# A change to a kernel

A Trainium2 kernel in raw Bass. Each change is traced through the code before it is run; then its result is given, and at the end why.

## The inputs

From the reference program:

~~~python
kernel_name = 'mk_prb_d2_jaxref_r4_2d0a06'
~~~

The reference program's inputs, by name, type and shape:

~~~text
L0_attn_seq_embeddings: float32 [8, 1024, 256]
L0_attn_in_proj_w: float32 [1024, 256]
L0_attn_conv_w: float32 [512, 1, 4]
L0_attn_conv_b: float32 [512]
L0_attn_x_proj_w: float32 [96, 512]
L0_attn_dt_proj_w: float32 [512, 64]
L0_attn_dt_proj_b: float32 [512]
L0_attn_A_log: float32 [512, 16]
L0_attn_D: float32 [512]
L0_attn_out_proj_w: float32 [256, 512]
L0_attn_ffn_w1: float32 [1024, 256]
L0_attn_ffn_b1: float32 [1024]
L0_attn_ffn_w2: float32 [256, 1024]
L0_attn_ffn_b2: float32 [256]
L0_ffn_scores: float32 [1024, 8]
L0_ffn_expert_weights: float32 [1024, 2]
L0_ffn_top_experts: int32 [1024, 2]
L0_ffn_w1: float32 [256, 2048]
L0_ffn_w2: float32 [2048, 256]
L1_attn_qkv_w: float32 [256, 768]
L1_attn_qkv_b: float32 [768]
L1_attn_w1_write: float32 [256, 64]
L1_attn_w2_write: float32 [256, 64]
L1_attn_w1_read: float32 [256, 64]
L1_attn_w2_read: float32 [256, 64]
L1_attn_memv_w: float32 [256, 256]
L1_attn_memv_b: float32 [256]
L1_attn_memg_w: float32 [256, 16]
L1_attn_memg_b: float32 [16]
L1_attn_mem_scale: float32 [16]
L1_attn_out_w: float32 [256, 256]
L1_attn_out_b: float32 [256]
L1_attn_J: float32 [6, 6]
L1_attn_decays: float32 [16]
L1_ffn_W1: float32 [1024, 256]
L1_ffn_b1: float32 [1024]
L1_ffn_W2: float32 [256, 1024]
L1_ffn_b2: float32 [256]
L1_ffn_scale: float32 []
~~~

## The kernel

This version passes the check below. Parts that the changes do not touch are left out, as marked.

~~~python
from contextlib import ExitStack
import concourse.bass as bass
from concourse import mybir
F32 = mybir.dt.float32
F32R = mybir.dt.float32r
BF16 = mybir.dt.bfloat16
ALU = mybir.AluOpType
ACT = mybir.ActivationFunctionType
AX_X = mybir.AxisListType.X
P = 128
B, S, D = 8, 1024, 256
NT = S // P
KD = D // P
HALF = 512
NC = S // HALF
TC = HALF // P
DI, NS, DTR, NCONV = 512, 16, 64, 4
MI = DI // P
FF = 1024
MF = FF // P
ME = 2048 // P
H, DH, NG = 16, 16, 8
# ... lines 23 to 28 left out
FCH = 3
# ... lines 30 to 32 left out
FR = 7 * H
EPS = 1e-5
MOE_PASSES = NC * (ME // MF)
# ... lines 36 to 41 left out
    at, out = 0, {}
# ... lines 43 to 50 left out
def ring_plan(units, orders=None):
    plan, owner, turn = {}, {}, {"a": {}, "v": {}}
    for name, _, drainers in units if orders is None else ():
# ... lines 54 to 63 left out
        for bank in banks:
# ... lines 65 to 67 left out
        for bank in banks:
            owner[bank] = mine
        assert name not in plan
        plan[name] = (banks, n + 1, need, mine)
    return plan
def moe_part(v):
# ... lines 74 to 80 stand in the diff
STEPS = ND * NS * MD
# ... lines 82 to 102 left out
def piece_of(j, e, u, d):
    n = u - sum(m + 1 < u for m in POOL_STATES)
    return ((j * ND + e) * (NS + 1 - len(POOL_STATES)) + n) * MD + d
def side_units(i):
# ... lines 107 to 135 left out
    if p_on:
        out += [("h", p, m) for m in range(6, MF)]
    return out
# ... lines 139 to 145 stand in the diff
        at = max(at, float(i * STEPS))
        for unit in side_units(i):
# ... lines 148 to 154 left out
LATE = {"p": 0.2, "a": 0.18, "v": 0.16, "g": 0.12, "s": 0.06}
# ... lines 156 to 164 stand in the diff
    tasks, before = {}, {}
    def add(engine, unit, length, tick, *after, late=None):
        kind = (engine, unit[0])
        tasks[(engine,) + unit] = (length, tick, [a for a in after + (before.get(kind),) if a],
                                    LATE[engine] if late is None else late)
        before[kind] = (engine,) + unit
    def only(condition, name):
        return name if condition else None
    for q in range(NH * ND):
        j, e = q // ND, q % ND
        at = q * NS * MD
# ... lines 176 to 180 left out
        for n in range(NS):
# ... lines 182 to 193 left out
            for d in range(MD):
# ... lines 195 to 208 left out
                if not by_pool(n):
                    full_ring = piece - d + 1 - W_SLOTS
# ... lines 211 to 217 stand in the diff
    for c, k in [(1, k) for k in range(KD)]:
        add("p", ("xt", 0, c, k), LENGTH0["xt"], 2 + k, ("a", "norm", 0, NT - 1))
        add("a", ("xt", 0, c, k), EMPTY0["xt"], 2 + k, ("p", "xt", 0, c, k))
# ... lines 221 to 224 left out
    for v in range(MOE_PASSES):
        r, c = moe_part(v)
        at = MOE_FROM + MOE_STEPS * v
# ... lines 228 to 236 left out
        for name, done in ((("expert_up",), ("p", "mh", NC - 1, MF - 1)), (("expert_down",), ("p", "mo", NC - 1, TC - 1))):
            if v == NC - 1:
                add("s", name, 0.6, at + MOE_STEPS / 2, done, late=9.0)
        for name, done in ((("up",), ("p", "mh", MOE_PASSES - 1, MF - 1)), (("down",), ("p", "mo", MOE_PASSES - 1, TC - 1)),
# ... lines 241 to 246 stand in the diff
            "xt": lambda: [("a", "norm", j, TC * unit[2] + TC - 1), ("p", "res", NC * (j - 1) + unit[2], TC - 1),
                           ("p", "xm", NC * (j - 1) + unit[2], MI - 1),
                           only(j == 1, ("p", "mh", MOE_PASSES - NC + unit[2], MF - 1))],
# ... lines 250 to 259 left out
            "mu": lambda: [("v", "gather", j)],
            "var": lambda: [("a", "square", j)]}[kind]()
        empties = {
# ... lines 263 to 268 stand in the diff
            "var": lambda: [("a", "centre", j - 1)]}.get(kind, list)()
        add("p", unit, LENGTH0[kind], start + LEAD0["side"], *after)
# ... lines 271 to 278 left out
        elif kind == "dl" and last == MI - 1:
            add("a", ("soft", j), 4.4, start + 2, ("a",) + unit)
# ... lines 281 to 296 stand in the diff
    for b in range(B):
        at = (b * NC - 2) * STEPS + 30
# ... lines 299 to 310 left out
    for name, (length, tick, after, late) in tasks.items():
# ... lines 312 to 328 left out
    out, at = [], 0
    for one in unit:
# ... lines 331 to 334 left out
    plan, at, out = {}, 0, []
    for g in range(PAIRS):
        for n, unit in enumerate(EXP_UNITS):
# ... lines 338 to 347 left out
EXPS_AT = exps_plan()
def exps_of(g, jt, ch):
    for n, unit in enumerate(EXP_UNITS):
        for one, off, width in places(unit, exp_width)[0]:
            if one == (jt, ch):
                at, both, _ = EXPS_AT[g, n]
# ... lines 354 to 356 left out
WIDE_BANKS = ([4, 5], [6, 7], [0, 1])
# ... lines 358 to 364 stand in the diff
           "wo": 0.61, "mt": 0.25, "ot": 0.96}
# ... lines 366 to 373 left out
def layer1_tasks():
    tasks, before, place = {}, {}, {}
    def add(engine, unit, length, tick, *after, late=None):
        kind = (engine, unit[0])
        tasks[(engine,) + unit] = (length, tick, [a for a in after + (before.get(kind),) if a],
                                    LATE[engine] if late is None else late)
        before[kind] = (engine,) + unit
    def spread(units, first, span):
        total, at = sum(LENGTH[u[0]] for u in units), 0.0
# ... lines 383 to 385 left out
    def dense(unit, *after, a=(), v=()):
        kind = unit[0]
        add("p", unit, LENGTH[kind], place[unit], *after)
        if kind in EMPTY_A:
            add("a", unit, EMPTY_A[kind], place[unit], ("p",) + unit, *a)
        if kind in EMPTY_V:
            add("v", unit, EMPTY_V[kind], place[unit], (("a" if kind in ("xt", "qk", "pa", "pb") else "p"),) + unit, *v)
# ... lines 393 to 404 left out
        for n, unit in enumerate(MAX_UNITS):
# ... lines 406 to 414 left out
        for n, unit in enumerate(EXP_UNITS):
# ... lines 416 to 434 left out
        spread(tiles("xt", b) + [("qk", 2 * b, i, c) for i in range(2) for c in range(NC)], first, SPANS["early"])
        spread([u for c in range(NC) for u in
                [(kind, b, t) for t in range(TC * c, TC * (c + 1)) for kind in ("pa", "pb")] + [("lt", b, c), ("jw", b, c)]
                + [(kind, b, c, ch) for ch in range(FCH) for kind in ("fw", "fr")] + [("ms", b, c, i) for i in range(2)]],
               first, SPANS["late"])
        spread([("qk", 2 * b + 1, i, c) for i in range(2) for c in range(NC)], first, SPANS["second"])
        spread([(kind, b, r) for kind in ("e1", "e2") for r in range(4)]
               + [u for q in range(-1, NQ) for u in [("f1", b, q + 1, i) for i in range(MF // 2) if q + 1 < NQ]
                  + [("o", b, q, t) for t in range(TQ) if q >= 0]],
               first, SPANS["mlp"])
        spread(tiles("zt", b) + [("wo", b, i) for i in range(NT // 2)], first + ROW, SPANS["close"])
    for b in range(B):
# ... lines 447 to 457 left out
        for i in range(2):
            add("s", ("rows", b, i), 3.3, start - 8, ("v", "split", b), ("p", "e2", b - 1, 3) if b else None,
                late=3.0)
        for c, k in [u[2:] for u in tiles("xt", b)]:
# ... lines 462 to 465 left out
        for c in range(NC):
            for t in range(TC * c, TC * (c + 1)):
# ... lines 468 to 476 stand in the diff
            add("v", ("square", b, c), 1.86, at, ("v", "lines", b, TC * c + TC - 1),
                ("g", "feat_w", n // NC, n % NC) if n >= 0 else None)
# ... lines 479 to 495 left out
        for kind in ("e1", "e2"):
            for r in range(4):
                dense((kind, b, r), ("s", "rows", b, 1), ("p", "ms", b, NC - 1, 1), v=[("s", "up1" if kind == "e1" else "down1", b)])
        at = place["e1", b, 0]
# ... lines 500 to 519 left out
    return tasks
# ... lines 521 to 527 stand in the diff
    if unit[1] in ("sm", "st"):
# ... lines 529 to 538 left out
        part = max(1e-9, min((window + 1) * WINDOW - now, length / pace))
# ... lines 540 to 559 left out
    for name, (_, _, after, _) in tasks.items():
# ... lines 561 to 565 left out
    free, orders, banks = {e: 0.0 for e in "pavgs"}, {e: [] for e in "pavgs"}, {}
# ... lines 567 to 569 left out
    for _ in tasks:
# ... lines 571 to 596 left out
        start, _, name = best
        length, _, _, late = tasks[name]
        end, e, unit = start + length, name[0], name[1:]
# ... lines 600 to 611 left out
        elif e in "av" and unit in banks:
# ... lines 613 to 618 left out
        for one in followers[name]:
# ... lines 620 to 627 left out
def all_tasks():
    tasks, late = layer0_tasks(), layer1_tasks()
    last, scanned = NH - 1, ("v", "gate", NH * ND - 1)
# ... lines 631 to 641 left out
    more = {("s", "fetch", 0): rows_read, ("g", "clear", 0): [scanned], ("g", "clear", 5): [("s", "keep", B - 1)],
            ("a", "split", 0): [("g", "clear", 0)], ("p", "xt", 0, 0, 0): [scanned],
            ("p", "qk", 0, 0, 0): [("s", "early")], ("p", "pa", 0, 0): [("s", "early")],
            ("a", "pa", 0, 0): [("a", "m", last, KD - 1)], ("p", "pb", 0, 0): [("v", "zeros")], ("a", "xt", 0, 0, 0): [("v", "zeros")],
            ("s", "stack", 0): [("g", "clear", 3)], ("v", "sm", 0, 0): [("a", "later"), ("g", "clear", 1)],
            ("p", "pv", 0, 0): [("g", "clear", 4)], ("v", "square", 0, 0): [("v", "o", last, TC - 1)],
            ("s", "resid", 0): [("s", "keep", B - 1)], ("s", "weights"): [("s", "keep", B - 1)], ("p", "wo", 0, 0): [("s", "weights")],
            ("s", "up1", 0): [("v", "o", last, TC - 1)],
            ("v", "pa", 1, 0): [("g", "clear", 5)], ("v", "pb", 1, 0): [("s", "keep", B - 1)]}
    for name, (length, tick, after, wait) in late.items():
        mine = [a[:1] + ("L1",) + a[1:] if a in late and a not in rows_read else a for a in after + more.get(name, [])
                if a in late or a in tasks]
# ... lines 654 to 670 left out
    for unit in PE_ORDER:
        if unit in BANKS:
            out.append((unit, BANKS[unit], ("a" if unit in by_act else "") + ("v" if unit in by_dve else "")))
    return out
PLAN = ring_plan(bank_units(), {"a": prelude_units() + ACT_ORDER, "v": DVE_ORDER})
L0_PLAN = {unit: entry for unit, entry in PLAN.items() if unit[0] != "L1"}
L1_PLAN = {unit[1:]: entry for unit, entry in PLAN.items() if unit[0] == "L1"}
def build(nc, x_in, w_in, p_in, moe1_in, moe2_in, resid, out):
    ctx = ExitStack()
    with ctx:
        def sb(name, shape, dt=F32, where=ctx):
            return where.enter_context(nc.sbuf_tensor(name, shape, dt))
        def sem(name):
            return ctx.enter_context(nc.semaphore(name))
# ... lines 685 to 689 left out
        def place(at, *buffers):
            views = []
            for name, shape, *dt in buffers:
                views.append(nc.alloc_sbuf_tensor_at(name, shape, dt[0] if dt else F32, offset=at))
                n = 4
                for extent in shape[1:]:
                    n *= extent
                at += -(-n // 32) * 32
            assert at <= arena_end, (at, arena_end)
            return views + [at]
        def param(name):
            a, b = P_AT[name]
            return p_all[:, a:b]
        ident = param("ident")
# ... lines 704 to 714 left out
        gate1, raw_at = place(tail_at, ("gate1", [P, TC, DI]))
# ... lines 716 to 726 stand in the diff
        vals_cols = NT * H * VC1 + VP - VC1
# ... lines 728 to 733 left out
        OUT_AT = W_AT["out"][0]
        ln1_stats, ln1_mv, ln1_rstd, xn1, xT_hi, rows, later, w_hi, xT_lo, w_lo, body_at = place(
# ... lines 736 to 744 left out
        w_raw, _ = place(body_at - -(-4 * (OUT_AT - L0_COLS) // 32) * 32, ("w_raw", [P, OUT_AT - L0_COLS]))
# ... lines 746 to 753 stand in the diff
        g1_raw, _ = place(body_at + 4 * KD * FF, ("g1_raw", [P, KD, FF]))
        g1_hi, g1_lo, g2, h_at = place(body_at, ("g1_hi", [P, KD, FF], F32R), ("g1_lo", [P, KD, FF], F32R), ("g2", [P, MF, D]))
        h1, h1_end = place(h_at, ("h1", [P, 2, MF, QUARTER]))
        x_row, z1, vals1, zT, w_out, _ = place(
            max(late_at, h1_end), ("x_row", [P, NT, D]), ("z1", [P, NT, D]), ("vals1", [P, vals_cols]), ("zT", [P, KD, S]),
            ("w_out", [P, KD, D]))
        xT, z, vals = (xT_hi, xT_lo), (z0, z1), (vals0, vals1)
        square, _ = place(lines_at, ("square", [P, TC, 2 * H, 6]))
        prod = xn1[0:FR, 0:FCH * HALF // D, :].rearrange("p a d -> p (a d)").rearrange("p (c n) -> p c n", c=FCH)
        stacks = nc.dram_tensor("stacks", (2 * B, 2, P, 3, S), F32, kind="Internal").ap()
        ps = ctx.enter_context(nc.psum_tensor("ps", [P, 8, 512], F32))
        def acc_tile(tt):
            return ps[:, tt // 2, (tt % 2) * D:(tt % 2 + 1) * D]
        def state_bank(k):
            return ps[:, DECAY_BANKS[k % len(DECAY_BANKS)], :]
        def of_pair(tile, e):
            return tile[:, e * MD * P:(e + 1) * MD * P]
        params_in = sem("params_in")
        params_more_in = sem("params_more_in")
        weights_in = sem("weights_in")
        mlp0_up_in = sem("mlp0_up_in")
# ... lines 775 to 789 left out
        x0_stored = sem("x0_stored")
        x_fetched = sem("x_fetched")
        x_again = sem("x_again")
        x_kept = sem("x_kept")
# ... lines 794 to 818 left out
        held_added = sem("held_added")
# ... lines 820 to 826 stand in the diff
        row_root = sem("row_root")
# ... lines 828 to 836 left out
        setup1_v = sem("setup1_v")
# ... lines 838 to 845 left out
        ring_filled = sem("ring_filled")
        drained_a = sem("drained_a")
        drained_v = sem("drained_v")
# ... lines 849 to 851 left out
        resid_in = sem("resid_in")
# ... lines 853 to 858 stand in the diff
        lines_done = sem("lines_done")
# ... lines 860 to 883 left out
        def claim(plan, unit):
            banks, _, need, _ = plan[unit]
# ... lines 886 to 890 left out
        def full(eng, plan, unit):
            banks, ready, _, _ = plan[unit]
            eng.wait_ge(ring_filled, ready)
            return ps[:, banks[0]:banks[-1] + 1, :].rearrange("p b n -> p (b n)")
        def drained(eng, plan, unit, who):
            eng.wait_ge(drained_a if who == "a" else drained_v, plan[unit][3][who])
# ... lines 897 to 916 left out
        def parts_done(b, part=1):
# ... lines 918 to 927 left out
        def tokens(t, n=P, shift=1):
            return slice(shift + t * P, shift + t * P + n)
# ... lines 930 to 941 left out
        def _(sp):
# ... lines 943 to 1027 left out
            def attention_task(task):
# ... lines 1029 to 1032 left out
                elif kind == "weights":
                    sp.wait_ge(x_kept, 16 * B)
                    sp.dma_start(w_out[:, :, :], w_in[:, OUT_AT:MLP1_AT].rearrange("p (k n) -> p k n", k=KD)).then_inc(out_in, 16)
                elif kind in ("up1", "down1"):
                    if n == 0:
                        drained(sp, L0_PLAN, ("o", NH - 1, TC - 1), "v")
                    full(sp, plan, ("ms", n, NC - 1, 1))
                    if kind == "up1":
                        sp.dma_start(g1_raw[:, :, :], w_in[:, MLP1_AT:MLP1_AT + KD * FF]
                                     .rearrange("p (k n) -> p k n", k=KD)).then_inc(mlp1_up_in, 16)
# ... lines 1043 to 1045 left out
                elif kind == "fetch":
                    sp.wait_ge(x_kept, 16 * (n + 1))
# ... lines 1048 to 1095 left out
                elif kind == "resid":
                    if n:
                        sp.wait_ge(out_left, 16 * (NT // 2) * n)
# ... lines 1099 to 1104 stand in the diff
                    sp.dma_start(out[n, 2 * i * P:(2 * i + 2) * P, :].rearrange("(t p) d -> p t d", p=P),
# ... lines 1106 to 1114 left out
        def _(pe):
            mm, tp = nc.tensor.matmul, nc.tensor.transpose
            def side(unit):
# ... lines 1118 to 1172 left out
                elif kind == "o":
# ... lines 1174 to 1178 left out
                    pe.wait_ge(mlp0_down_in, 16)
# ... lines 1180 to 1185 stand in the diff
                    drained(pe, L0_PLAN, ("xt", 0, c, KD - 1), "a")
# ... lines 1187 to 1304 left out
            def dense(unit):
                kind, b = unit[0], unit[1]
                three = [(k, by, of) for k in range(KD) for by, of in ((0, 0), (0, 1), (1, 0))]
                if unit == ("xt", 0, 0, 0):
                    pe.wait_ge(y_gated, TC * NH * ND)
                elif unit == ("qk", 0, 0, 0):
# ... lines 1311 to 1318 stand in the diff
                    pe.wait_ge(xn_done, NT * b + TC * (c + 1))
                    for tt in range(TC):
                        last = tp(bank[:, tt * P:(tt + 1) * P], xn1[:, TC * c + tt, k * P:(k + 1) * P], ident)
                elif kind == "qk":
                    group, i, c = unit[1:]
                    b, g, w = group // 2, group % 2, weight_parts("qk")
                    drained(pe, plan, ("xt", b, c, KD - 1), "v")
# ... lines 1326 to 1328 left out
                elif kind == "pa":
                    t, w = unit[2], weight_parts("ta")
                    drained(pe, plan, ("xt", b, t // TC, KD - 1), "v")
                    for n, (k, by, of) in enumerate(three):
                        last = mm(bank[:, 0:464], xT[of][:, k, tokens(t)], w[by][:, k, :], start=(n == 0),
                                  stop=(n == len(three) - 1))
# ... lines 1335 to 1345 stand in the diff
                    for tt in range(TC):
                        last = tp(bank[0:6 * H, tt * P:(tt + 1) * P],
                                  lines[:, c, tt, 0:H, :].rearrange("p h j -> p (h j)"), ident)
                elif kind == "jw":
                    drained(pe, plan, ("lt", b, unit[2]), "a")
# ... lines 1351 to 1359 left out
                elif kind == "ms":
                    c, i = unit[2:]
                    pe.wait_ge(prod_summed, (FCH - 1) * (NC * b + c + 1))
                    for j in range(2):
                        tt = 2 * i + j
# ... lines 1365 to 1417 left out
        def _(act):
            def f(out_, in_, func, **kw):
                return nc.scalar.activation(out_, in_, func, **kw)
# ... lines 1421 to 1433 left out
            def drain(unit):
# ... lines 1435 to 1465 left out
                elif kind == "dl":
# ... lines 1467 to 1470 left out
                    f(delta[j % 2][:, m, :], bank, ACT.Identity, bias=param("dtb")[:, m:m + 1]).then_inc(drained_a, 1)
                elif kind == "yt":
# ... lines 1473 to 1481 stand in the diff
            def task_of(task):
                kind, j = task[0], task[1]
                if kind == "silu_x":
                    drained(act, L0_PLAN, ("cv", j, MI - 1), "a")
# ... lines 1486 to 1519 left out
                elif kind == "square":
                    act.wait_ge(row_apart, j + 1)
                    f(row_q[:, 1:2], row_q[:, 4:5], ACT.Identity, scale=row_q[:, 4:5], bias=row_mv[:, 1:2]).then_inc(row_square, 1)
                elif kind == "shift":
                    drained(act, L0_PLAN, ("mu", j), "v")
                    act.wait_ge(row_inverse, j + 1)
                    f(row_q[:, 2:3], row_q[:, 0:1], ACT.Copy, scale=row_q[:, 3:4]).then_inc(row_shift, 1)
                elif kind == "norm":
# ... lines 1528 to 1533 stand in the diff
# ... lines 1534 to 1565 left out
            def attention_task(task):
# ... lines 1567 to 1570 left out
                elif kind == "st":
# ... lines 1572 to 1575 left out
                    f(exps[:, at:at + width].rearrange("p (i n) -> p i n", i=2), both, ACT.Exp,
                      scale=float(DH) ** -0.5).then_inc(drained_a, 1)
# ... lines 1578 to 1588 left out
                elif kind == "deviation":
                    act.wait_ge(ln_var, n + 1)
                    act.wait_ge(xn_done, NT * n)
                    f(ln1_rstd[:, :], ln1_mv[:, :, 1], ACT.Sqrt, bias=eps).then_inc(ln_sqrt, 1)
                elif kind == "split":
# ... lines 1594 to 1597 left out
                    f(split_hi, xn1[0:2 * NT + 2, 0, :], ACT.Copy).then_inc(split_done, 1)
# ... lines 1599 to 1605 stand in the diff
                    own = part_of_weights(n)
                    f(w_hi[:, own], w_raw[:, own], ACT.Copy).then_inc(weights_hi, 1)
                elif kind == "above":
# ... lines 1609 to 1611 left out
                    f(g1_hi[:, :, at], g1_raw[:, :, at], ACT.Copy).then_inc(g1_above, 1)
                elif kind == "qk":
# ... lines 1614 to 1618 left out
                    f(parts[:, c, 0, :], bank, ACT.Identity, bias=param("qkb")[:, col:col + 1]).then_inc(drained_a, 1)
                elif kind == "pa":
                    t = task[2]
# ... lines 1622 to 1631 stand in the diff
                elif kind == "lt":
                    f(linesT[:, :], full(act, plan, task)[0:6 * H, :], ACT.Copy).then_inc(drained_a, 1)
                elif kind == "jw":
                    f(jlines[:, :, :, :].rearrange("p t h j -> p (t h j)"), full(act, plan, task)[:, 0:TC * 6 * H],
                      ACT.Copy).then_inc(drained_a, 1)
# ... lines 1637 to 1651 left out
                elif kind == "f1":
                    q, bank = task[2], full(act, plan, task)
                    for j in range(2):
                        m = 2 * task[3] + j
                        last = f(h1[:, q % 2, m, :], bank[:, j * QUARTER:(j + 1) * QUARTER], ACT.Identity,
                                 bias=param("gb1")[:, m:m + 1])
# ... lines 1658 to 1671 left out
        def _(dve):
# ... lines 1673 to 1676 left out
            def row_task(task):
# ... lines 1678 to 1697 left out
                elif kind == "mo":
# ... lines 1699 to 1701 left out
                    if r:
                        drained(dve, L0_PLAN, ("mo", task[1] - NC, tt), "v")
                    else:
                        dve.wait_ge(setup_v, 1)
# ... lines 1706 to 1729 stand in the diff
                elif kind == "mu":
                    bank = full(dve, L0_PLAN, task)
# ... lines 1732 to 1734 left out
                    V.tensor_tensor(row_q[:, 4:5], row_mv[:, 0:1], bank[:, 0:1], ALU.subtract).then_inc(row_apart, 1)
                    V.tensor_scalar(row_q[:, 0:1], bank[:, 0:1], -1.0, None, ALU.mult).then_inc(drained_v, 1)
# ... lines 1737 to 1754 left out
            def weigh(k):
# ... lines 1756 to 1762 left out
                V.tensor_tensor(heavy[:, piece % W_SLOTS, :], c_wide[:, g % C_SLOTS, :], state_bank(k),
                                ALU.mult).then_inc(weighed, 1)
            def gate_pair(j, e):
# ... lines 1766 to 1774 stand in the diff
                dve.wait_ge(driven, g + 1)
# ... lines 1776 to 1785 left out
            scale, rate, rates = param("scale"), param("decay")[0:FR, :], param("ew")[0:FR, 0:FCH]
# ... lines 1787 to 1823 left out
            def attention_task(task):
# ... lines 1825 to 1827 left out
                elif kind == "zeros":
# ... lines 1829 to 1836 stand in the diff
                    for t in (2 * task[2], 2 * task[2] + 1):
                        V.bn_stats(ln1_stats[:, t, :], xn1[:, t, :]).then_inc(stats_seen, 1)
# ... lines 1839 to 1944 left out
                elif kind == "e1":
# ... lines 1946 to 1948 left out
                    V.scalar_tensor_tensor(own, full(dve, plan, task).rearrange("p (k n) -> p k n", k=KD), scale, own,
                                           ALU.mult, ALU.add).then_inc(drained_v, 1)
                elif kind == "e2":
# ... lines 1952 to 1954 left out
                    own = g2[:, :, at].rearrange("p (q e) n -> p q e n", e=2)
# ... lines 1956 to 1962 stand in the diff
                    bank = full(dve, plan, task)
                    dve.wait_ge(biased, b + 1)
                    V.tensor_tensor(x_row[:, t, :], bank[:, 0:D], x_row[:, t, :], ALU.add).then_inc(drained_v, 1)
# ... lines 1966 to 1984 left out
        def _(pool):
# ... lines 1986 to 2037 left out
            def attention_task(task):
                kind, n = task[0], task[1]
                if kind == "clear":
# ... lines 2041 to 2049 left out
                    else:
                        if n == 5:
                            pool.wait_ge(x_kept, 16 * B)
                        one = vals[n - 4]
# ... lines 2054 to 2056 left out
                elif kind == "select":
                    drained(pool, plan, ("st",) + task[1:], "a")
                    for jt, ch in EXP_UNITS[task[2]]:
                        at, apart, off, _ = exps_of(n, jt, ch)
# ... lines 2061 to 2079 left out
                        .then_inc(z_done, 1)
# ... lines 2081 to 2086 stand in the diff
                    right = pt2[:, t % TC, :].rearrange("p (l i) -> p l i", i=4)
                    G.tensor_tensor(outer[:, t % 2], left.unsqueeze(3).broadcast_to([P, 2 * H, 4, 4]),
                                    right.unsqueeze(2).broadcast_to([P, 2 * H, 4, 4]), ALU.mult).then_inc(outer_done, 1)
                elif kind == "sum":
                    c, ch = task[2:]
                    drained(pool, plan, ("fr", n, c, ch), "v")
# ... lines 2093 to 2186 left out
~~~

## The check

Each version is built for the chip and then run in the instruction-level simulator with its race detector on. The run must end, and the outputs must be finite and agree with the reference within bounds. A version can fail by a data race, a semaphore race, a deadlock, NaN or inf, wrong values, a read of memory that it has not written, or a refusal by the build. The simulator fills memory that was never written with NaN and refuses most reads of bytes that still belong to an earlier tile.

## Change 1, to the kernel above

~~~diff
--- before.py
+++ after.py
@@ -74,7 +74,7 @@
     return v // NC, v % NC
 def prelude_units():
     return ([("xt", 0, 0, k) for k in range(KD)] + [("xm", 0, m) for m in range(MI)] + [("cv", 0, m) for m in range(MI)]
-            + [("res", 0, t) for t in range(2)] + [("xd", 0)] + [("dl", 0, m) for m in range(MI)])
+            + [("res", 0, t) for t in range(2)] + [("bias", 0), ("xd", 0)] + [("dl", 0, m) for m in range(MI)])
 NH = B * NC
 ND = 2
 MD = MI // ND
@@ -139,7 +139,7 @@
 PASSES = {"xt": 0.55, "xm": 2, "cv": 4, "yt": 0.55, "res": 2, "m": 4, "xd": 4, "h": 2, "dl": 1, "o": 4.5,
           "mu": 0.2, "var": 0.2}
 PER_STEP = 1.42
-DRAINS = {"o": "v", "mu": "v", "var": "v"}
+DRAINS = {"o": "a", "mu": "v", "var": "v"}
 def side_times():
     at, out = 0.0, []
     for i in range(NH + 2):
@@ -156,9 +156,9 @@
 TO_POOL = 0.09
 OWN = {"p": 0.0, "a": 0.13, "v": 0.13, "g": 0.04}
 LENGTH0 = {"xt": 0.44, "xm": 1.72, "cv": 3.44, "res": 1.72, "xd": 3.46, "dl": 1.05, "yt": 0.44, "m": 3.46, "h": 1.72,
-           "o": 3.68, "mu": 0.2, "var": 0.2, "mh": 1.72, "mo": 3.46}
+           "o": 3.68, "mu": 0.2, "var": 0.2, "mh": 1.72, "mo": 3.46, "fix": 1.6}
 EMPTY0 = {"xt": 0.48, "xm": 0.49, "cv": 0.58, "res": 0.49, "xd": 0.48, "dl": 0.59, "yt": 0.48, "m": 0.48, "h": 0.58,
-          "o": 0.33, "mu": 0.14, "var": 0.1, "mh": 0.49, "mo": 0.38}
+          "o": 0.36, "mu": 0.14, "var": 0.1, "mh": 0.49, "mo": 0.38}
 MOE_FROM, MOE_STEPS = 0, 32
 LEAD0 = {"side": 12, "add": 2}
 def layer0_tasks():
@@ -211,7 +211,7 @@
                     add("v", ("weigh", k), 0.59, k + 1.5, ("v", "scan", k), ("s", "c", g),
                         only(full_ring >= 0, ("p", "add", full_ring)))
                     add("p", ("add", piece), 0.44, k + LEAD0["add"], ("v", "weigh", k))
-        add("v", ("gate", q), 1.32, at + NS * MD + 0.7, ("p", "add", piece_of(j, e + 1, 0, 0) - 1),
+        add("v", ("gate", q), 1.15, at + NS * MD + 0.7, ("p", "add", piece_of(j, e + 1, 0, 0) - 1),
             ("p", "held", q, POOL_STATES[-1]), ("a", "silu_g", j))
     for t in range(TC, NT):
         add("a", ("norm", 0, t), 0.49, t - TC - 2)
@@ -241,6 +241,9 @@
                            (("first",), ("v", "mo", MOE_PASSES - 1, TC - 1))):
             if v == MOE_PASSES - 1:
                 add("s", name, 0.6, at + MOE_STEPS / 2, done, late=9.0)
+    at = MOE_FROM + MOE_STEPS * MOE_PASSES
+    add("p", ("fix", 0), LENGTH0["fix"], at, ("s", "up"))
+    add("v", ("fix", 0), 0.15, at, ("p", "fix", 0))
     for unit, start, _ in side_times():
         kind, j, last = unit[0], unit[1], unit[-1]
         after = {
@@ -263,6 +266,7 @@
             "cv": lambda: [("a", "skip", ND * (j - 1) - 1, MD - 1), ("g", "du", j - 2, ND - 1)],
             "xd": lambda: [("s", "rows", j - 1)],
             "dl": lambda: [("g", "du", j - 2, ND - 1), ("a", "decay", STEPS * (j - 1) - 1)],
+            "h": lambda: [("v", "fix", 0)] if j == 0 else [],
             "yt": lambda: [("a", "xm", min((j + 2) // NC * NC, (B - 1) * NC), MI - 1)],
             "o": lambda: [("s", "keep", j // NC - 1) if j else ("s", "first")] if j % NC == 0 and last == 0 else [],
             "mu": lambda: [("a", "square", j - 1), ("a", "shift", j - 1)],
@@ -281,16 +285,16 @@
         elif kind == "h" and last == MF - 1:
             add("a", ("gelu", j), 6.1, start + 2, ("a",) + unit)
         elif kind == "o":
-            add("v", ("spread", j, last), 0.335, start + 3, ("v",) + unit, ("v", "gather", j // NC - 1))
+            add("v", unit, 0.335, start, ("p",) + unit, ("v", "gather", j // NC - 1))
             if j % NC == NC - 1 and last == TC - 1:
-                add("v", ("gather", j // NC), 0.2, start + 4, ("v", "spread", j, last), ("a", "square", j // NC - 1))
+                add("v", ("gather", j // NC), 0.2, start + 4, ("v",) + unit, ("a", "square", j // NC - 1))
         elif kind == "mu":
             add("a", ("square", j), 0.25, start + 3, ("v",) + unit)
         elif kind == "var":
             add("a", ("deviation", j), 2.8, start + 4, ("v",) + unit)
             add("v", ("inverse", j), 0.2, start + 4, ("a", "deviation", j))
             add("a", ("shift", j), 0.25, start + 4, ("v", "inverse", j))
-            add("a", ("centre", j), 1.9, start + 5, ("a", "shift", j))
+            add("a", ("centre", j), 1.9, start + 5, ("a", "shift", j), ("a", "o", NC * j + NC - 1, TC - 1))
             for i in range(TC):
                 add("g", ("join", j, i), 1.23, start + 8, ("a", "centre", j), ("s", "again", j))
             add("s", ("keep", j), 0.5, start + 9, ("g", "join", j, TC - 1), late=5.5)
@@ -358,7 +362,7 @@
 DENSE_BANKS = ([3], [0], [1], [4], [5], [6], [7])
 PARTNER = {0: 1, 1: 0, 4: 5, 5: 4, 6: 7, 7: 6}
 PV_BANK = 2
-LENGTH = {"xt": 0.44, "qk": 1.40, "pa": 1.28, "pb": 1.40, "lt": 0.44, "jw": 0.89, "fw": 0.44, "fr": 0.44, "ms": 0.44,
+LENGTH = {"xt": 0.44, "qk": 1.40, "pa": 1.28, "pb": 0.92, "lt": 0.44, "jw": 0.89, "fw": 0.44, "fr": 0.44, "ms": 0.44,
           "zt": 0.44, "wo": 1.72, "e1": 0.23, "e2": 0.23, "f1": 1.46, "o": 3.44}
 EMPTY_A = {"xt": 0.48, "qk": 0.59, "pa": 0.33, "pb": 0.13, "lt": 0.5, "jw": 0.44, "zt": 0.49, "f1": 0.73, "mt": 0.25}
 EMPTY_V = {"xt": 0.6, "qk": 0.66, "pa": 0.42, "pb": 0.34, "fw": 1.36, "fr": 0.67, "ms": 0.11, "e1": 0.66, "e2": 0.66, "o": 0.34,
@@ -468,9 +472,14 @@
                 n = NT * b + t
                 dense(("pa", b, t), ("v", "xt", b, t // TC, KD - 1), ("v", "weights_lo", 1), ("p", "o", b - 1, NQ - 1, TQ - 1) if b else None,
                       ("v", "gate", b - 1, NC - 1) if b else None, ("p", "zt", b - 2, NC - 1, KD - 1) if b > 1 else None,
-                      a=[("g", "outer", (n - TC) // NT, (n - TC) % NT)] if n >= TC else [])
-                dense(("pb", b, t), ("p", "pa", b, t))
-                add("g", ("outer", b, t), 1.05, place["pb", b, t], ("a", "pb", b, t),
+                      a=([("g", "outer", (n - TC) // NT, (n - TC) % NT)] if n >= TC else []) + ([("s", "shift", b - 1, NC - 1)] if b and t == 0 else []))
+                dense(("pb", b, t), ("p", "pa", b, t), a=[("s", "shift", b - 1, NC - 1)] if b else [])
+                if t % TC == TC - 1:
+                    add("s", ("shift", b, c), 0.8, place["pb", b, t], ("a", "pb", b, t),
+                        ("g", "outer", (n - TC) // NT, (n - TC) % NT) if n >= TC else None, late=2.2)
+            for t in range(TC * c, TC * (c + 1)):
+                n = NT * b + t
+                add("g", ("outer", b, t), 1.05, place["pb", b, t], ("s", "shift", b, c),
                     ("v", "lines", (n - 2) // NT, (n - 2) % NT) if n >= 2 else None)
                 add("v", ("lines", b, t), 0.6, place["pb", b, t], ("g", "outer", b, t))
             at, n = place["lt", b, c], NC * b + c - 1
@@ -521,7 +530,7 @@
 WINDOW, LOW = 3.413, 0.44
 ACTIVE0 = {"add": 1.2, "held": 1.2, "xt": 1.2, "yt": 1.2, "dl": 0.5, "mu": 0.0, "var": 0.0}
 ACTIVE = {"xt": 1.2, "zt": 1.2, "lt": 1.1, "fw": 1.1, "fr": 1.1, "ot": 1.2, "mt": 1.2, "jw": 0.72, "ms": 0.24, "e1": 0.03, "e2": 0.03,
-          "pb": 0.62, "f1": 0.92}
+          "f1": 0.92}
 def active_of(unit, length):
     if unit[0] != "L1":
         return ACTIVE0.get(unit[0], 1.0)
@@ -716,11 +725,11 @@
         raw, w_up0, mT, w_down0, h0_at = place(
             raw_at, ("raw", [P, MI, NCONV - 1 + HALF]), ("w_up0", [P, KD, FF]), ("mT", [P, KD, HALF]),
             ("w_down0", [P, MF, D]))
-        (h0, neg_a, ew_sum, ln_stats, ln_mv, ln_rstd, ln_shift, row_stats, row_mv, row_q, carry, tail, mix, x_row0, ln_minus, _) = place(
+        (h0, neg_a, ew_sum, ln_stats, ln_mv, ln_rstd, ln_shift, row_stats, row_mv, row_q, carry, tail, mix, x_row0, ln_minus, late_bias, _) = place(
             h0_at, ("h0", [P, MF, HALF]), ("neg_a", [P, MI * NS]), ("ew_sum", [P, NT]), ("ln_stats", [P, NT, 6]),
             ("ln_mv", [P, NT, 2]), ("ln_rstd", [P, NT]), ("ln_shift", [P, NT]), ("row_stats", [P, NT, 6]),
             ("row_mv", [P, 2]), ("row_q", [P, 8]), ("carry", [P, ND, NS, MD]), ("tail", [P, MI, NCONV - 1]),
-            ("mix", [P, NT, D]), ("x_row0", [P, NT, D]), ("ln_minus", [P, NT]))
+            ("mix", [P, NT, D]), ("x_row0", [P, NT, D]), ("ln_minus", [P, NT]), ("late_bias", [P, KD]))
         yT, _ = place(raw_at, ("yT", [P, MI, HALF]))
         xm, delta, gate = (xm0, xm1), (delta0, delta1), (gate0, gate1)
         bc_dram = nc.dram_tensor("bc_dram", (NH, NS, 2, HALF), F32, kind="Internal").ap()
@@ -746,8 +755,8 @@
         split_hi, split_lo = rows[0:2 * NT + 2, 0, :], rows[96:98 + 2 * NT, 0, :]
         neg_hi, neg_lo = rows[32:32 + 2 * NT, 0, 0:P], rows[32:32 + 2 * NT, 0, P:]
         zero_rows = rows[80:82, 0, :]
-        pt1, pt2, outer, lines, norm, feat_w, feat_r, gsum, lines_at = place(
-            body_at, ("pt1", [P, TC, 2 * 4 * H]), ("pt2", [P, TC, 2 * 4 * H]), ("outer", [P, 2, 2 * H, 4, 4]),
+        pt1, pt2, ahead, outer, lines, norm, feat_w, feat_r, gsum, lines_at = place(
+            body_at, ("pt1", [P, TC, 2 * 4 * H]), ("pt2", [P, TC, 2 * 4 * H]), ("ahead", [P, NT + 1, 64]), ("outer", [P, 2, 2 * H, 4, 4]),
             ("lines", [P, 2, TC, 2 * H, 6]), ("norm", [P, TC * 2 * H]), ("feat_w", [P, TC, NPQ * H]),
             ("feat_r", [P, TC, NPQ * H]), ("gsum", [FR, FCH, 1 + HALF]))
         linesT, jlines, late_at = place(lines_at, ("linesT", [6 * H, HALF]), ("jlines", [P, TC, H, 6]))
@@ -820,7 +829,6 @@
         y_gated = sem("y_gated")
         gelu_done = sem("gelu_done")
         tile_mixed = sem("tile_mixed")
-        tile_stats = sem("tile_stats")
         row_gathered = sem("row_gathered")
         row_apart = sem("row_apart")
         row_square = sem("row_square")
@@ -853,6 +861,8 @@
         split_done = sem("split_done")
         rows_in = sem("rows_in")
         outer_done = sem("outer_done")
+        ahead_set = sem("ahead_set")
+        shifted = sem("shifted")
         lines_read = sem("lines_read")
         lines_sq = sem("lines_sq")
         lines_sqrt = sem("lines_sqrt")
@@ -1099,6 +1109,14 @@
                     else:
                         sp.wait_ge(x_kept, 16 * B)
                     sp.dma_start(x_row[:, :, :], resid[n + 1].rearrange("(t p) d -> p t d", p=P)).then_inc(resid_in, 16)
+                elif kind == "shift":
+                    c = task[2]
+                    drained(sp, plan, ("pb", n, TC * c + TC - 1), "a")
+                    sp.wait_ge(ahead_set, n + 1)
+                    if NC * n + c:
+                        sp.wait_ge(outer_done, TC * (NC * n + c))
+                    sp.dma_start(pt1[1:P, :, 0:64], ahead[0:P - 1, TC * c + 1:TC * (c + 1) + 1, :]).then_inc(shifted, 16)
+                    sp.dma_start(pt1[0:1, :, 0:64], ahead[P - 1:P, TC * c:TC * (c + 1), :]).then_inc(shifted, 16)
                 elif kind == "store":
                     i = task[2]
                     drained(sp, plan, ("wo", n, i), "v")
@@ -1180,6 +1198,17 @@
                     for m in range(MF):
                         last = mm(bank[:, 0:D], h0[:, m, t * P:(t + 1) * P], w_down0[:, m, :], start=False,
                                   stop=(m == MF - 1), skip_group_check=True)
+                elif kind == "bias":
+                    pe.wait_ge(params_more_in, 16)
+                    for k in range(KD):
+                        last = tp(bank[:, k * P:(k + 1) * P], param("fb2")[:, k * P:(k + 1) * P], ident)
+                elif kind == "fix":
+                    drained(pe, L0_PLAN, ("bias", 0), "a")
+                    pe.wait_ge(mlp0_up_in, 16)
+                    for m in range(MF):
+                        for k in range(KD):
+                            last = mm(bank[:, m:m + 1], w_up0[:, k, m * P:(m + 1) * P], late_bias[:, k:k + 1],
+                                      start=(k == 0), stop=(k == KD - 1))
                 elif kind == "mh":
                     r, c = moe_part(j)
                     m = unit[2]
@@ -1311,8 +1340,6 @@
                     pe.wait_ge(weights_lo, 1)
                 elif unit == ("pa", 0, 0):
                     pe.wait_ge(weights_lo, 2)
-                elif unit == ("pb", 0, 0):
-                    pe.wait_ge(setup1_v, 2)
                 bank = claim(plan, unit)
                 if kind == "xt":
                     c, k = unit[2:]
@@ -1335,11 +1362,8 @@
                 elif kind == "pb":
                     t, w = unit[2], weight_parts("tb")
                     for n, (k, by, of) in enumerate(three):
-                        mm(bank[:, 0:D], xT[of][:, k, tokens(t)], w[by][:, k, 0:D], start=(n == 0),
-                           stop=(n == len(three) - 1), skip_group_check=True)
-                    for n, (k, by, of) in enumerate(three):
-                        last = mm(bank[:, D:D + 64], xT[of][:, k, tokens(t, shift=0)], w[by][:, k, D:D + 64],
-                                  start=(n == 0), stop=(n == len(three) - 1), skip_group_check=True)
+                        last = mm(bank[:, 0:D + 64], xT[of][:, k, tokens(t)], w[by][:, k, :], start=(n == 0),
+                                  stop=(n == len(three) - 1))
                 elif kind == "lt":
                     c = unit[2]
                     pe.wait_ge(lines_done, NC * b + c + 1)
@@ -1473,9 +1497,19 @@
                     act.wait_ge(tail_done, min((j + 2) // NC + 1, B))
                     f(yT[:, unit[2], :], bank, ACT.Copy).then_inc(drained_a, 1)
                 elif kind == "m":
-                    f(mT[:, unit[2], :], bank, ACT.Copy).then_inc(drained_a, 1)
+                    f(mT[:, unit[2], :], bank, ACT.Identity, bias=late_bias[:, unit[2]:unit[2] + 1]).then_inc(drained_a, 1)
+                elif kind == "bias":
+                    f(late_bias[:, :], bank[:, 0:D].rearrange("p (k n) -> p k n", k=KD)[:, :, 0], ACT.Copy).then_inc(drained_a, 1)
+                elif kind == "o":
+                    t = TC * (j % NC) + unit[2]
+                    if unit[2] == 0 and j % NC == 0:
+                        act.wait_ge(x0_stored, 16)
+                        if j:
+                            act.wait_ge(x_kept, 16 * (j // NC))
+                    f(mix[:, t, :], bank[:, 0:D], ACT.Copy).then_inc(drained_a, 1)
                 elif kind == "h":
                     m = unit[2]
+                    drained(act, L0_PLAN, ("fix", 0), "v")
                     f(h0[:, m, :], bank, ACT.Identity, bias=param("fb1")[:, m:m + 1]).then_inc(drained_a, 1)
                 elif kind == "mh":
                     f(h0[:, unit[2], :], bank, ACT.Copy).then_inc(drained_a, 1)
@@ -1528,6 +1562,7 @@
                     norm_tile(j, task[2])
                 elif kind == "centre":
                     act.wait_ge(row_shift, j + 1)
+                    drained(act, L0_PLAN, ("o", NC * j + NC - 1, TC - 1), "a")
                     f(mix[:, :, :], mix[:, :, :], ACT.Identity, scale=row_q[:, 3:4], bias=row_q[:, 2:3])\
                         .then_inc(centred, 1)
                 else:
@@ -1599,7 +1634,7 @@
                 elif kind == "xt":
                     c, k = task[2:]
                     if (n, c, k) == (0, 0, 0):
-                        act.wait_ge(setup1_v, 2)
+                        act.wait_ge(setup1_v, 1)
                     f(xT_hi[:, k, tokens(TC * c, HALF)], full(act, plan, task), ACT.Copy).then_inc(drained_a, 1)
                 elif kind == "weights_hi":
                     act.wait_ge(weights1_in, 16)
@@ -1622,10 +1657,17 @@
                     bank = full(act, plan, task)
                     if NT * n + t >= TC:
                         act.wait_ge(outer_done, NT * n + t - TC + 1)
+                    if t == 0:
+                        if n:
+                            act.wait_ge(shifted, 32 * NC * n)
+                        f(ahead[:, 0, :], ident[:, 0:64], ACT.Copy, scale=0.0).then_inc(ahead_set, 1)
                     f(pt1[:, t % TC, 64:128], bank[:, D:D + 64], ACT.Copy)
                     f(pt2[:, t % TC, :], bank[:, D + 64:D + 192], ACT.Copy).then_inc(drained_a, 1)
                 elif kind == "pb":
-                    f(pt1[:, task[2] % TC, 0:64], full(act, plan, task)[:, D:D + 64], ACT.Copy).then_inc(drained_a, 1)
+                    bank = full(act, plan, task)
+                    if n:
+                        act.wait_ge(shifted, 32 * NC * n)
+                    f(ahead[:, task[2] + 1, :], bank[:, D:D + 64], ACT.Copy).then_inc(drained_a, 1)
                 elif kind == "length":
                     act.wait_ge(lines_sq, NC * n + task[2] + 1)
                     f(norm[:, :], norm[:, :], ACT.Sqrt).then_inc(lines_sqrt, 1)
@@ -1706,24 +1748,16 @@
                         dve.wait_ge(x0_in, 16)
                     V.scalar_tensor_tensor(mix[:, t, :], bank[:, 0:D], ew_sum[:, t:t + 1], mix[:, t, :], ALU.mult,
                                            ALU.add).then_inc(drained_v, 1)
+                elif kind == "fix":
+                    V.tensor_tensor(param("fb1"), param("fb1"), full(dve, L0_PLAN, task)[:, 0:MF], ALU.subtract).then_inc(drained_v, 1)
                 elif kind == "o":
                     j, tt = task[1], task[2]
-                    t = TC * (j % NC) + tt
                     bank = full(dve, L0_PLAN, task)
-                    if tt == 0 and j % NC == 0:
-                        dve.wait_ge(x0_stored, 16)
-                        if j:
-                            dve.wait_ge(x_kept, 16 * (j // NC))
-                    V.tensor_tensor(mix[:, t, :], bank[:, 0:D], param("fb2"), ALU.add).then_inc(drained_v, 1)
-                elif kind == "spread":
-                    j, tt = task[1], task[2]
-                    t = TC * (j % NC) + tt
-                    drained(dve, L0_PLAN, ("o", j, tt), "v")
                     if j // NC:
                         dve.wait_ge(row_gathered, j // NC)
-                    V.bn_stats(row_stats[:, t, :], mix[:, t, :]).then_inc(tile_stats, 1)
+                    V.bn_stats(row_stats[:, TC * (j % NC) + tt, :], bank[:, 0:D]).then_inc(drained_v, 1)
                 elif kind == "gather":
-                    dve.wait_ge(tile_stats, NT * (b + 1))
+                    drained(dve, L0_PLAN, ("o", NC * b + NC - 1, TC - 1), "v")
                     if b:
                         dve.wait_ge(row_square, b)
                     V.bn_aggr(row_mv[:, :], row_stats[:, :, :].rearrange("p a b -> p (a b)")).then_inc(row_gathered, 1)
@@ -1766,9 +1800,9 @@
                 dve.wait_ge(piece_added, piece_of(j, e + 1, 0, 0))
                 dve.wait_ge(held_added, len(POOL_STATES) * (j * ND + e + 1))
                 dve.wait_ge(gate_silu, j + 1)
-                for t in range(TC):
-                    part = of_pair(gate[j % 2][:, t, :], e)
-                    V.tensor_tensor(part, acc_tile(t), part, ALU.mult).then_inc(y_gated, 1)
+                part = gate[j % 2][:, :, e * MD * P:(e + 1) * MD * P]
+                V.tensor_tensor(part, ps[:, 0:2, :].rearrange("p b (h d) -> p (b h) d", h=2), part, ALU.mult)\
+                    .then_inc(y_gated, TC)
             def scan(k):
                 j, e, n, d = k // STEPS, k // (NS * MD) % ND, k // MD % NS, k % MD
                 g = k // MD
@@ -1829,8 +1863,6 @@
                     drained(dve, L0_PLAN, ("yt", NH - 2, MI - 1), "a")
                     drained(dve, L0_PLAN, ("res", NH - 1, TC - 1), "a")
                     drained(dve, L0_PLAN, ("dl", NH - 1, MI - 1), "a")
-                    for one in xT:
-                        V.memset(one[:, :, 0:1].bitcast(F32), 0.0).then_inc(setup1_v, 1)
                     V.tensor_tensor(param("outb"), param("outb"), param("gb2"), ALU.add).then_inc(setup1_v, 1)
                 elif kind == "stats":
                     dve.wait_ge(x_loaded, 16 * (b + 1))
@@ -1956,7 +1988,7 @@
                     V.scalar_tensor_tensor(own, outer_part, scale, own, ALU.mult, ALU.add).then_inc(drained_v, 1)
                 elif kind == "bias":
                     dve.wait_ge(resid_in, 16 * (b + 1))
-                    dve.wait_ge(setup1_v, 3)
+                    dve.wait_ge(setup1_v, 1)
                     V.tensor_tensor(x_row[:, :, :], x_row[:, :, :], wide(param("outb"), NT), ALU.add).then_inc(biased, 1)
                 elif kind == "o":
                     t = TQ * task[2] + task[3]
@@ -2081,6 +2113,7 @@
                 elif kind == "outer":
                     t = task[2]
                     drained(pool, plan, ("pb", n, t), "a")
+                    pool.wait_ge(shifted, 32 * (NC * n + t // TC + 1))
                     if NT * n + t >= 2:
                         pool.wait_ge(lines_read, NT * n + t - 1)
                     left = pt1[:, t % TC, :].rearrange("p (l i) -> p l i", i=4)
~~~

### Trace

1. The hunks in order.
- `prelude_units` gains `("bias", 0)`. `DRAINS["o"]` becomes `"a"`. Lengths change, and tasks `fix` on p and v are added.
- `h` of j=0 follows `("v","fix",0)`. `spread` is replaced by a DVE task `o` beside the ACT task `o`. `centre` follows `("a","o",…)`.
- `pb` shrinks to one group. A `shift` task appears on SP, and `outer` follows it.
- New buffers are `late_bias` [P,2] and `ahead` [P,9,64]. `tile_stats` goes; `ahead_set` and `shifted` come.
- PE gains `bias` and `fix`. ACT gains `bias` and `o`, and its `m`, `h`, `pa`, `pb` change. DVE gains `fix`, and its `o`, `gather`, gate and `zeros` change. Pool `outer` waits on `shifted`.

2. Is the bias algebra right? The old `o` added `param("fb2")`, shape [P,D], after the matmuls. Now each 128-column chunk of it is transposed, and column 0 goes to `late_bias[:, k]`. This is right if the rows are equal, as the old add implies for a per-feature bias. `m` is drained with that bias, so `mT` carries fb2. `h` would then gain W_up^T·fb2, and `fix` subtracts exactly that from `fb1`. The start of `o`'s group is left out, but `start=False` in its h0 loop fits a seed taken from `mT`. The values agree on that reading.

3. `fix` in PSUM: for m=0, 1, …, 7, k=0 starts and k=1 stops, each in its own column. The next start clears bits, not data, and no other group is open. The operands are SBUF fp32 and the output is one column. PE waits for ACT's `bias` and for `mlp0_up_in`. ACT's `h` waits for `("fix",0)` by "v". The task graph puts `fix` before `h` of j=0, so no cycle shows.

4. ACT reads `late_bias` in `m` with no wait on the line. `soft_pair` of j=0 is ordered after `dl`, which follows `bias` in the prelude. The wait code of `soft_pair` is left out, though `drained_a` is cumulative and `silu_x` shows the pattern. No printed fault arises here.

5. Shift arithmetic: `pb` of t writes `ahead[:, t+1]`.
- For c=0, tt=0: rows 1..127 come from `ahead[0:127, 1]` and row 0 from `ahead[127, 0]`, which is zero.
- For tt=3: slots 4 and 3.
- For c=1, tt=0: slots 5 and 4; the last is slot 8, inside NT+1 = 9.

This is the previous-token shift that the old `shift=0` matmul gave. Slot 0 is rewritten each batch by `scale=0.0` on `ident`, which is finite.

6. Count of `shifted`: two DMAs add 32 per (n,c). Pool waits 32, 64, …, 32·16. SP issues shift k only after `outer_done >= 4k`, and those outers needed `shifted >= 32k`. An increment of a later shift therefore cannot fill an earlier wait. ACT's `32*NC*n` protects `ahead` before the rewrite; the DMA reads of batch n-1 are complete by then. SP's wait on the last `pb` of the chunk covers earlier `pb` drains, because same-kind tasks are chained, and `ahead_set >= n+1` covers slot 0.

7. Does `outer` see `pt1[:, :, 64:128]` and `pt2`? It waits for `pb` by "a", and only PE orders pb after pa. On ACT, could pa(4) be held by outer 0 while pb(4) goes first? The graph allows it. Pool would need pa(7) to lie behind pb(7). Outer 3 comes about one shift and four 1.05 products after pb(3), while PE needs four pa+pb pairs (2.2 each) plus other units. The planned slack is in favour. The final order is not printed.

8. Overlay: `ahead` starts 4096 bytes past `body_at` and ends at 6400, inside `g1_hi` (8192). `g1_hi` is filled late in the batch, after features that need `outer` and so `shifted`. The next batch's pa on PE comes after the last `o` of the batch before in the graph, and `ahead` is written only after pa or pb is full. It shares the protection of `pt1`. The arena total cannot be formed; growth is 2304 bytes and 32 bytes.

9. `zeros`: the two memset increments go and one remains. Waits of 2 and 3 become 1, and PE's wait on it goes with its only reader of column 0. The counts fit.

10. Gate: `ps[:, 0:2, :]` as (b h) has steps 512 and 256, so it merges to step 256, count 4, like `acc_tile`. One PSUM input is legal. The increment of TC keeps the total at TC·NH·ND. The Trainium skill speaks of compute semaphores stepping by 1, but a builder refusal of 4 is not shown.

11. ACT `o`: the waits on `x0_stored` and `x_kept` moved with the write of `mix`. `centre` waits for the last `o` by "a". `gather` waits for the last DVE `o`. `row_stats` reuse is held by `row_gathered`. All are closed for SBUF.

12. Who else reads the bank of `o`? ACT: `f(mix[:, t, :], bank[:, 0:D], ACT.Copy)`. DVE: `V.bn_stats(row_stats[…], bank[:, 0:D])` after `full(dve, L0_PLAN, task)` and, from j=2 on, a wait for DVE's own `row_gathered`. Does anything order the two? `full` waits on `ring_filled` alone, the same value for both. DVE has no `drained(…, "a")`, and ACT has no wait on "v". The graph says `("p",) + unit` for the DVE task, so even the planned start may coincide (0.36 and 0.335 long). The old code had DVE alone read the bank, then `mix`, so the removal of `spread` exposed this pair.

13. Does a read against a read matter? The Trainium skill's PSUM page says that ScalarE and VectorE reading one bank and quadrant together raise PSUM_COLLISION, reads against reads included, with wrong data returned. Here all four quadrants and the same columns coincide. In layer 1, DVE tasks of `xt`, `qk`, `pa`, `pb` are placed after `("a",) + unit`. For `pa` and `pb` the printed ACT outputs give no obvious data reason, which fits deliberate avoidance of this conflict. `o` has 64 tiles, so an overlap is very likely somewhere.

14. Weighing: the unordered ACT and DVE reads of each layer-0 `o` bank are the one fault the printed lines support, present from the first `o` tile. The order of pa and pb on ACT is a lesser possibility. If the detector ignores read against read, the version likely passes, since values and counts agree. The forecast is a PSUM bank conflict, with real doubt about whether the check reports it.

Verdict before the run: it fails with a data race (chance of passing: 45 in 100).

### Result

The version failed with a data race.

~~~text
PsumBankConflict: PSUM bank conflict (core 0): Activation READ(ps) and the earlier DVE READ(ps) both use PSUM bank 6, partitions 0-31, and nothing orders them: the earlier instruction is DVE instruction #344 and engine Activation is only synchronized with DVE instructions through #335.
Prior Instruction I-38677 : DVE BNStats wait:S[ring_filled]>=133 out=[dt.float32@row_stats_76_set:[[48, 128], [1, 6]]] in=[dt.float32@ps_set+3072:[[4096, 128], [1, 256]]]  update:S[drained_v]++1
Current Instruction I-28537 : ACT Activation wait:S[x0_stored]>=16 out=[dt.float32@mix_81_set:[[2048, 128], [1, 256]]] in=[dt.float32@ps_set+3072:[[4096, 128], [1, 256]], 0, 1, 0] func=ActivationFunctionType.Copy  update:S[drained_a]++1
~~~

## Trying a fix

Step 12 found it: I-38677 is DVE's `V.bn_stats` behind only `ring_filled`, I-28537 is ACT's copy into `mix`, both reading an `o` tile in bank 6. DVE must wait for ACT's drain, and the planned `o` task must follow it too.

~~~diff
--- before.py
+++ after.py
@@ -286,5 +286,5 @@
             add("a", ("gelu", j), 6.1, start + 2, ("a",) + unit)
         elif kind == "o":
-            add("v", unit, 0.335, start, ("p",) + unit, ("v", "gather", j // NC - 1))
+            add("v", unit, 0.335, start, ("a",) + unit, ("v", "gather", j // NC - 1))
             if j % NC == NC - 1 and last == TC - 1:
                 add("v", ("gather", j // NC), 0.2, start + 4, ("v",) + unit, ("a", "square", j // NC - 1))
@@ -1756,4 +1756,5 @@
                     if j // NC:
                         dve.wait_ge(row_gathered, j // NC)
+                    drained(dve, L0_PLAN, ("o", j, tt), "a")
                     V.bn_stats(row_stats[:, TC * (j % NC) + tt, :], bank[:, 0:D]).then_inc(drained_v, 1)
                 elif kind == "gather":
~~~

Each `V.bn_stats` now starts after ACT's copy of its tile has completed, and the planned orders follow the same edge, so no cycle should arise. The next user of the bank likely still waits for both drains through `claim`. No count or buffer changes. The remaining risk is a planned order that shifts elsewhere, or a later fault in `shift`, `ahead` or layer 1 that the first stop hid. Chance of passing: 77 in 100.

The patched version passed the check.

The run confirms that the ordered pair passes; the patched version was not run on a chip. The patch cures the fault: it gives up the start of `V.bn_stats` ahead of ACT's copy, and keeps DVE's read of the bank and the removal of `spread`. No run tested the wait and the planned edge apart, so the "must" on the plan is not proven. The "must" on DVE's wait is too strong as well: a wait of ACT for DVE's drain would also order the two reads. That `claim` waits for both drains rests on left-out lines.

## Why change 1 failed

The rule that decides the case comes from the Trainium skill's PSUM page: two engines may not use one bank and quadrant unordered, and two reads count. Before the change DVE alone read the bank, and `spread` took its statistics from `mix`.

A chip is exposed too. The page measured ScalarE read with VectorE read raising PSUM_COLLISION on 20/20 executes when the streams overlapped, mostly with wrong data. This kernel on a chip: not run.

The trace in hindsight. The forecast before the run was right, though held with doubt. Steps 12 and 13 decided it, and the result settles the doubt in step 14 whether the detector reports two reads.

The recounts hold: 16·4 = 64 tiles, `ahead` 9·64·4 = 2304 bytes ending at 6400, 32 per shift over 16 chunks.

Step 7 left the order of `pa` and `pb` on ACT open. The patched version passed without an edit to those lines, so the check found neither a race nor a deadlock there in its own planned order; that says nothing of every other order. Steps 2 and 4 rested on left-out lines, the start of the `o` group and the waits of `soft_pair`. Step 13's reading of layer 1 as deliberate avoidance was a guess.

To carry over. When a ScalarE task and a VectorE task use the same PSUM bank and quadrant, look for an order between them even if both only read, by a wait of one on the other or through other waits; a shared wait for the bank to be full does not order the two against each other.
